# A change to a kernel

A Trainium2 kernel in raw Bass. Each change is traced through the code before it is run; then its result is given, and at the end why.

## The inputs

From the reference program:

~~~python
kernel_name = 'mk_vit_tower_cls_d1_tok_img512_d41d87'
~~~

The reference program's inputs, by name, type and shape:

~~~text
x: float32 [16, 32, 32, 29]
cls_tok: float32 [1, 1, 512]
L0_tok_W: float32 [29, 512]
L0_attn_log_lambda: float32 [128]
L0_attn_B: float32 [128, 512]
L0_attn_C: float32 [512, 128]
L0_attn_log_dt: float32 []
L0_ffn_Wa: float32 [3, 160, 160]
L0_ffn_ba: float32 [3, 160]
L0_ffn_Ws: float32 [3, 160, 160]
L0_ffn_bs: float32 [3, 160]
~~~

## The kernel

This version passes the check below. Parts that the changes do not touch are left out, as marked.

~~~python
import math
from contextlib import ExitStack
import numpy as np
import concourse.bass as bass
from concourse import mybir
F32 = mybir.dt.float32
F32R = mybir.dt.float32r
ALU = mybir.AluOpType
ACT = mybir.ActivationFunctionType
AX = mybir.AxisListType
def position_table(seq_len, d_model):
    position = np.arange(seq_len, dtype=np.float32)[:, None]
# ... lines 13 to 17 left out
def after(eng, sem, count):
    if isinstance(count, int) and count <= 0:
# ... lines 20 to 27 stand in the diff
    D = tok_w.shape[1]
    NS = B.shape[0]
    TOK = GRID_H * GRID_W
    TPG = 4
    GT = TPG * P
    TILES = TOK // P
    GROUPS = BATCH * TOK // GT
    DC = D // P
    BLK = 32
    NB = P // BLK
    RG = NS + BLK
    GE = Wa.shape[1]
    REM = GE - P
    EPS = 1e-5
    HALF = 0.5
    NIB_A, OPC_ADD, ALU_LO, OP_START = 0, 25, 16, 10
    IN_OP = OP_START + OPC_ADD
    X_OP = 80 + OPC_ADD
    FIELDS, NIB = 4, 16
    YC = X_OP + 2
    RESULT = 100
    OUT_LO, CARRY = 128, 160
    NFEAT = 9
    KF = 2 * 2 * NFEAT
    MAGIC = 1.5 * 2.0 ** 23
    assert D == 512 and NS == P and F <= BLK - 1 and TILES == 2 * TPG and REM == 32
    xf = x.rearrange("b h w f -> (b h w) f")
    pipes = ((Wa, ba), (Ws, bs))
    ctx = ExitStack()
    with ctx:
        def sb(name, shape, dt=F32):
            return ctx.enter_context(nc.sbuf_tensor(name, shape, dt))
        def sem(name):
            return ctx.enter_context(nc.semaphore(name))
        ident = sb("ident", [P, P])
        tri = sb("tri", [P, P])
        pe_sb = sb("pe_sb", [P, TILES, D])
        pe_state = sb("pe_state", [P, TILES, NS])
        pe_var = sb("pe_var", [P, TILES, BLK])
# ... lines 67 to 70 left out
        r_x = sb("r_x", [P, RG], F32R)
        CT = sb("CT", [P, D])
        w_feat = sb("w_feat", [KF, 8, P], F32R)
        w2_main = sb("w2_main", [P, 2, P])
# ... lines 75 to 82 stand in the diff
        carry_cls = sb("carry_cls", [P, 1])
        B_sb = sb("B_sb", [P, D])
        C_sb = sb("C_sb", [P, DC, P])
# ... lines 86 to 90 left out
        BW = sb("BW", [P, DC, RG])
        W4T = sb("W4T", [P, DC, P])
        peT = sb("peT", [P, 2, D])
# ... lines 94 to 102 left out
        top1 = sb("top1", [P, 2, GE])
        bot1 = sb("bot1", [REM, 2, GE])
        diag1 = sb("diag1", [P, P])
        spread1 = sb("spread1", [P, 2, P])
        top0 = sb("top0", [P, 2, GE])
        rem0 = sb("rem0", [P, GE])
        bias_main = sb("bias_main", [P, 2, 2])
        bias_rem = sb("bias_rem", [P, 2])
# ... lines 111 to 123 left out
        xT = sb("xT", [P, 2, GT], F32R)
        q_prod = sb("q_prod", [P, TPG, F])
        q_sum = sb("q_sum", [P, TPG])
        ve1 = sb("ve1", [P, TPG])
        sd1 = sb("sd1", [P, TPG])
        rs1 = sb("rs1", [P, 4, TPG])
        state_raw = sb("state_raw", [P, TPG, NS])
# ... lines 131 to 133 left out
        h1 = sb("h1", [P, 2, TPG, D])
        st2 = sb("st2", [P, TPG, 6])
        mv2 = sb("mv2", [P, TPG, 2])
        ve2 = sb("ve2", [P, TPG])
        sd2 = sb("sd2", [P, TPG])
        rs2 = sb("rs2", [P, 4, TPG])
# ... lines 140 to 142 left out
        first_hit = sb("first_hit", [P, TPG, FIELDS, NIB])
        hit_max = sb("hit_max", [P, TPG, FIELDS])
        hit_pos = sb("hit_pos", [P, TPG, FIELDS])
        marks = sb("marks", [P, TPG, 3])
        both = sb("both", [P, TPG, 2])
        masks = sb("masks", [P, 2, TPG, 2])
        active = sb("active", [P, 2, TPG])
        feat = sb("feat", [P, TPG, NFEAT], F32R)
        feat_rows = sb("feat_rows", [P, TPG, P], F32R)
# ... lines 152 to 158 stand in the diff
        res_up = sb("res_up", [P, TPG, 2])
        res_int = sb("res_int", [P, TPG, 2])
        is_hot = sb("is_hot", [P, TPG, 2, NIB])
        is_hot2 = sb("is_hot2", [P, TPG, 2, NIB])
        carry_out = sb("carry_out", [P, TPG])
        o_sb = sb("o_sb", [P, 2, TPG, D])
# ... lines 165 to 185 stand in the diff
        h_ready = [sem(f"h_ready{c}") for c in range(TPG)]
        h_added = [sem(f"h_added{c}") for c in range(TPG)]
        h_stat, h_aggr = sem("h_stat"), sem("h_aggr")
        v2 = [sem(f"v2_{n}") for n in range(5)]
        ve2_ready, sd2_ready, scale_ready = sem("ve2_ready"), sem("sd2_ready"), sem("scale_ready")
        y_done, hits_done, max_done, pos_done, op_hi_done, marks_done, both_done, masks_done, feat_done = (
            sem(n) for n in ("y_done", "hits_done", "max_done", "pos_done", "op_hi_done", "marks_done",
                             "both_done", "masks_done", "feat_done"))
# ... lines 194 to 200 stand in the diff
        block = ctx.enter_context(nc.Block())
        def load_x(eng, g, row, par):
            after(eng, x_split, g - 2)
            after(eng, v1[1], g - 2)
            eng.dma_start(x_in[:, par, :, :], xf[bass.ds(row, GT), :].rearrange("(c p) f -> p c f", p=P)
                          ).then_inc(x_loaded[par], 16)
        def store(eng, g, b, half, par):
            after(eng, o_done, g + 1)
            eng.dma_start(out[b, 1 + half * GT:1 + (half + 1) * GT, :].rearrange("(c p) d -> p c d", p=P),
                          o_sb[:, par, :, :]).then_inc(o_stored[par], 16)
# ... lines 211 to 223 stand in the diff
            store(sp, 1, 0, 0, 1)
            load_x(sp, 4, 3 * GT, 0)
            store(sp, 2, 0, 1, 0)
            with sp.Fori(1, BATCH - 1) as b:
                for half in range(2):
                    load_x(sp, 2 * b + 3 + half, (2 * b + 2 + half) * GT, 1 - half)
                    store(sp, 2 * b + 1 + half, b, half, 1 - half)
            store(sp, GROUPS - 1, BATCH - 1, 0, 1)
            store(sp, GROUPS, BATCH - 1, 1, 0)
            sp.wait_ge(o_stored[1], 16 * BATCH)
            sp.wait_ge(o_stored[0], 16 * (BATCH + 1))
        @block.gpsimd
        def _(pool):
            g = nc.gpsimd
# ... lines 238 to 243 stand in the diff
            g.affine_select(out=ident[:, :], in_=ident[:, :], compare_op=ALU.not_equal, fill=1.0, base=0,
                            pattern=[[-1, P]], channel_multiplier=1).then_inc(const_step, 1)
            g.affine_select(out=tri[:, :], in_=tri[:, :], compare_op=ALU.is_ge, fill=0.0, base=0,
                            pattern=[[1, P]], channel_multiplier=-1).then_inc(const_step, 1)
# ... lines 248 to 250 left out
            g.iota(nib_w[:, :, :], pattern=[[0, FIELDS], [-1, NIB]], base=NIB, channel_multiplier=0, **imp).then_inc(const_step, 1)
            g.iota(hot[:, :], pattern=[[1, NIB]], base=0, channel_multiplier=0, **imp).then_inc(const_step, 1)
            g.memset(x_parts[:, :, :, :, :].bitcast(F32), 0.0).then_inc(const_step, 1)
            g.memset(zf[:, :, :, :], 0.0).then_inc(const_step, 1)
# ... lines 255 to 260 stand in the diff
                after(pool, xT_ready, n["g"] - 2)
                parts, xin = x_parts[:, par, :, :, :], x_in[:, par, :, :]
                g.tensor_tensor(parts[:, :, 0, 0:F], xin, ones4[:, :].unsqueeze(2).to_broadcast([P, TPG, F]), ALU.mult).then_inc(x_hi, 1)
# ... lines 264 to 276 left out
        def _(act):
            a = nc.scalar
            act.dma_start(ll_col[:, 0:1], log_lambda.unsqueeze(1)).then_inc(ld_lam, 16)
# ... lines 280 to 304 stand in the diff
            act.wait_ge(su_v, SU_CLIP)
            a.activation(decayT[:, :], decayT[:, :], ACT.Exp).then_inc(su_a, 1)
            a.activation(inv_decay[:, :, :], inv_decay[:, :, :], ACT.Exp, scale=-1.0).then_inc(su_a, 1)
            act.wait_ge(su_v, SU_CLSVE)
            a.activation(cls_sd[:, :], cls_ve[:, :], ACT.Sqrt).then_inc(su_a, 1)
# ... lines 310 to 316 stand in the diff
                act.wait_ge(featT_ready, s + 1)
                a.copy(featT[:, 0:n], ps_T[0:KF, 0:n]).then_inc(featT_copied, 1)
            def relu(s, k):
# ... lines 320 to 326 stand in the diff
                a.copy(xT[:, par, :], ps_T[:, :]).then_inc(xT_copied, 1)
            def sqrt1(g):
                act.wait_ge(v1[3], g)
                a.activation(sd1[:, :], ve1[:, :], ACT.Sqrt).then_inc(sd1_ready, 1)
# ... lines 331 to 333 left out
            def scale_out(s, par, tiles, nstore, last):
                act.wait_ge(scale_ready, s + 1)
                after(act, o_stored[par], 16 * nstore)
                for c in tiles:
                    ins = a.activation(o_sb[:, par, c, :], h1[:, par, c, :], ACT.Identity,
                                       bias=out_bias[:, par, c:c + 1], scale=out_scale[:, par, c:c + 1])
                if last:
                    ins.then_inc(o_scaled, 1)
# ... lines 342 to 361 stand in the diff
            step(0, 0, 0)
# ... lines 363 to 370 left out
        def _(dve):
            v = nc.vector
            done = [0]
            def su(ins):
                done[0] += 1
                ins.then_inc(su_v, 1)
                dve.wait_ge(su_v, done[0])
# ... lines 378 to 450 left out
            su(v.tensor_tensor(r_x[64:P, :], r_all[64:P, :], r_hi[64:P, :].bitcast(F32), ALU.subtract))
            dve.wait_ge(su_t, TS_CLST)
# ... lines 453 to 459 stand in the diff
            dve.wait_ge(su_t, TS_CLSU)
            v.tensor_copy(stateT_cls[:, :], bank[1][:, 0:P])
# ... lines 462 to 468 left out
            v.tensor_copy(w_feat[:, 0:4, :], bank[6][0:KF, :].rearrange("p (m k) -> p m k", m=4))
            v.tensor_copy(w_feat[:, 4:8, :], bank[7][0:KF, :].rearrange("p (m k) -> p m k", m=4))
# ... lines 471 to 505 stand in the diff
                                                 inv_decay[:, tile0 + c, :], ALU.mult, ALU.mult)
# ... lines 507 to 549 stand in the diff
                for c in range(nt):
# ... lines 551 to 556 stand in the diff
                v.scalar_tensor_tensor(first_hit[:, T, :, :].rearrange("p c f k -> p c (f k)"), fields, HALF, weights,
# ... lines 558 to 576 stand in the diff
                dve.wait_ge(masks_done, n)
                v.tensor_tensor(active[:, par, T], masks[:, par, T, 0], masks[:, par, T, 1], ALU.add)
                dve.wait_ge(feat_done, n)
                after(dve, featT_ready, g)
                for m in range(2):
                    ins = v.tensor_tensor(
                        feat_rows[:, T, m * KF // 2:(m + 1) * KF // 2].rearrange("p c (d f) -> p c d f", d=2),
# ... lines 584 to 634 stand in the diff
            with dve.Fori(1, BATCH - 1) as b:
                step(2 * b + 1, 1)
# ... lines 637 to 642 stand in the diff
            tile = lambda c: slice(c * P, (c + 1) * P)
            count = [0]
            def su(ins):
                count[0] += 1
                ins.then_inc(su_t, 1)
# ... lines 648 to 664 left out
            assert count[0] == TS_R
            for c in range(DC):
# ... lines 667 to 685 stand in the diff
            su(ins)
            assert count[0] == TS_CLSU
            pe_.wait_ge(ld_f1, 16 * 8)
# ... lines 689 to 705 left out
            def early_x(g, par):
                pe_.wait_ge(x_split, g)
                after(pe_, featT_copied, g - 1)
                for c in range(TPG):
                    ins = t.transpose(ps_T[:, tile(c)], x_parts[:, par, c, :, :].rearrange("p n k -> p (n k)").bitcast(F32),
                                      ident[:, :])
# ... lines 712 to 725 stand in the diff
                for c in range(TPG):
                    ins = t.matmul(ps_scan[:, tile(c)], state_in[:, c, :], tri[:, :], start=True, stop=True)
                ins.then_inc(scan_ready, 1)
            def mid_h(g, par, c):
                if c == 0:
                    pe_.wait_ge(stateT_ready, g)
                if c >= 2:
                    pe_.wait_ge(h_added[c - 2], g)
                else:
                    after(pe_, h_added[c + 2], g - 1)
                t.matmul(ps_h[c % 2][:, :], xT[:, par, tile(c)], w_x[:, :], start=True, stop=False)
                t.matmul(ps_h[c % 2][:, :], stateT[:, par, tile(c)], CT[:, :], start=False, stop=True
                         ).then_inc(h_ready[c], 1)
# ... lines 739 to 750 left out
            def back_1(s, k, n):
                if k == 0:
                    pe_.wait_ge(featT_copied, s + 1)
                bank_free(s, k)
                t.matmul(ps_f[k % 2][:, 0:n], w_feat[:, k, :], featT[:, 0:n], start=True, stop=True).then_inc(f_ready[k], 1)
            def back_2(s, q, n):
# ... lines 757 to 762 left out
                pe_.wait_ge(f_relu[4], s + 1)
                t.matmul(o, w2_rem_main[:, q, :], hid1[:, 4, 0:n], start=False, stop=True).then_inc(f_ready[k], 1)
# ... lines 765 to 802 stand in the diff
            step(0, 0)
            step(1, 1)
            step(2, 0)
            with pe_.Fori(1, BATCH - 1) as b:
                step(2 * b + 1, 1)
# ... lines 808 to 813 stand in the diff
    import concourse.bacc as bacc
# ... lines 815 to 830 left out
~~~

## The check

Each version is built for the chip and then run in the instruction-level simulator with its race detector on. The run must end, and the outputs must be finite and agree with the reference within bounds. A version can fail by a data race, a semaphore race, a deadlock, NaN or inf, wrong values, a read of memory that it has not written, or a refusal by the build. The simulator fills memory that was never written with NaN and refuses most reads of bytes that still belong to an earlier tile. The race detector takes semaphore waits and drains, with what follows from them, as order. Queue order serves between TensorE's matmuls and transposes, except in the row-tile case below; on another engine it does not order a compute instruction's write after an earlier compute instruction's read, whatever the distance. It also counts as data races, when nothing orders them, two engines on one PSUM bank and 32-partition quadrant, reads included; two matmuls from different row tiles of one tiling mode into one bank and quadrant; and two Pool instructions in which different Q7 cores both read or both write the same 16 partitions, the cores being counted from each operand's start partition. A wait on an engine's compute instruction covers its earlier compute instructions. Most reads of SBUF or PSUM bytes last written under another tensor's name are refused, padding included.

## Change 1, to the kernel above

~~~diff
--- before.py
+++ after.py
@@ -20,8 +20,8 @@
         return
     eng.wait_ge(sem, count)
 SU_CENTRED, SU_CLIP, SU_CLSVE, SU_CLSN, SU_BW, SU_CLST, SU_PE, SU_CLSU, SU_ALL = 6, 12, 15, 23, 24, 29, 37, 38, 39
-CONSTS = 13
-TS_W, TS_C, TS_R, TS_CLST, TS_PE, TS_CLSU, TS_FFN, TS_CLSH = 1, 2, 3, 4, 4, 21, 22, 23
+CONSTS = 17
+TS_W, TS_C, TS_R, TS_CLST, TS_PE, TS_CLSU, TS_FFN, TS_CLSH = 1, 2, 3, 4, 4, 13, 14, 15
 def vit_layer(nc, x, cls_tok, tok_w, log_lambda, B, C, log_dt, Wa, ba, Ws, bs, pe, out):
     P = 128
     BATCH, GRID_H, GRID_W, F = x.shape
@@ -75,8 +75,9 @@
         w2_main_rem = sb("w2_main_rem", [P, 2, REM])
         w2_rem_main = sb("w2_rem_main", [P, 2, P])
         w2_rem = sb("w2_rem", [P, P])
-        w3 = sb("w3", [P, 3, 6])
-        b3 = sb("b3", [P, 6])
+        w3 = sb("w3", [P, 3, REM])
+        b3 = sb("b3", [3 * REM, 1])
+        pick3 = sb("pick3", [3 * REM, 6])
         nib_w = sb("nib_w", [P, FIELDS, NIB])
         hot = sb("hot", [P, NIB])
         ones4 = sb("ones4", [P, TPG])
@@ -152,7 +153,7 @@
         featT = sb("featT", [KF, GT], F32R)
         hid1 = sb("hid1", [P, 5, GT])
         hid2 = sb("hid2", [P, 3, GT])
-        y3 = sb("y3", [P, TPG, 6])
+        y3T = sb("y3T", [3 * REM, GT])
         y3m = sb("y3m", [P, TPG, 6])
         res = sb("res", [P, TPG, 3])
         res_c = sb("res_c", [P, TPG, 2])
@@ -165,21 +166,22 @@
         bank = [ctx.enter_context(nc.psum_tensor(f"bank{n}", [P, 512], F32)) for n in range(8)]
         ps_T, ps_small, ps_state, ps_scan = bank[0], bank[1], bank[2], bank[3]
         ps_h, ps_f = bank[4:6], bank[6:8]
-        ps_var = ps_small[:, 0:TPG * BLK].rearrange("p (c k) -> p c k", c=TPG)
-        ps_y = ps_small[:, 256:256 + TPG * 6].rearrange("p (c k) -> p c k", c=TPG)
-        state_v = ps_state[:, :].rearrange("p (c k) -> p c k", c=TPG)
+        u3 = ps_state[:, 0:3 * RG].rearrange("p (c k) -> p c k", c=3)
+        u1 = ps_small[:, 0:RG].unsqueeze(1)
+        ps_y = ps_small[:, 0:TPG * 6].rearrange("p (c k) -> p c k", c=TPG)
         ld_b, ld_w, ld_c, ld_pe, ld_lam, ld_cls = (sem(n) for n in ("ld_b", "ld_w", "ld_c", "ld_pe", "ld_lam", "ld_cls"))
         ld_f1, ld_f0, ld_f3 = sem("ld_f1"), sem("ld_f0"), sem("ld_f3")
         zeroed = sem("zeroed")
         const_step = sem("const_step")
         su_v = sem("su_v")
         su_a = sem("su_a")
+        su_tp = sem("su_tp")
         su_t = sem("su_t")
         spread_done = sem("spread_done")
         x_loaded = [sem("x_loaded0"), sem("x_loaded1")]
         x_hi = sem("x_hi")
         x_split, xT_ready, xT_copied = sem("x_split"), sem("xT_ready"), sem("xT_copied")
-        var_ready, var_read, state_ready, state_read = sem("var_ready"), sem("var_read"), sem("state_ready"), sem("state_read")
+        u_ready, var_read, state_read = sem("u_ready"), sem("var_read"), sem("state_read")
         v1 = [sem(f"v1_{n}") for n in range(8)]
         sd1_ready = sem("sd1_ready")
         state_scaled, scan_ready, carry_ready, stateT_ready = sem("state_scaled"), sem("scan_ready"), sem("carry_ready"), sem("stateT_ready")
@@ -194,7 +196,7 @@
         rows_ready, featT_ready, featT_copied = sem("rows_ready"), sem("featT_ready"), sem("featT_copied")
         f_ready = [sem(f"f_ready{k}") for k in range(8)]
         f_relu = [sem(f"f_relu{k}") for k in range(8)]
-        y3_ready, y3_read = sem("y3_ready"), sem("y3_read")
+        y3_parts, y3_copied, y3_ready = sem("y3_parts"), sem("y3_copied"), sem("y3_ready")
         p3 = [sem(f"p3_{n}") for n in range(8)]
         o_scaled, o_done = sem("o_scaled"), sem("o_done")
         o_stored = [sem("o_stored0"), sem("o_stored1")]
@@ -211,13 +213,35 @@
         @block.sync
         def _(sp):
             sp.dma_start(B_sb[:, :], B).then_inc(ld_b, 16)
-            sp.wait_ge(zeroed, 1)
+            sp.wait_ge(zeroed, 4)
             for n in range(NB):
                 sp.dma_start(W4[n * BLK:n * BLK + F, :], tok_w).then_inc(ld_w, 16)
             sp.dma_start(pe_sb[:, :, :], pe.rearrange("(c p) d -> p c d", p=P)).then_inc(ld_pe, 16)
             sp.dma_start(cls_sb[:, :], cls_tok[0, :, :].to_broadcast([P, D])).then_inc(ld_cls, 16)
             load_x(sp, 1, 0, 1)
             load_x(sp, 2, GT, 0)
+            for m, (w, bb) in enumerate(pipes):
+                sp.dma_start(top1[:, m, :], w[1, 0:P, :]).then_inc(ld_f1, 16)
+                sp.dma_start(bot1[:, m, :], w[1, P:GE, :]).then_inc(ld_f1, 16)
+                sp.dma_start(top0[:, m, :], w[0, 0:P, :]).then_inc(ld_f0, 16)
+                sp.dma_start(bias_main[:, :, m:m + 1], bb[0:2, 0:P].rearrange("l (p o) -> p l o", o=1),
+                             allow_slow_non_contiguous=True).then_inc(ld_f0, 16)
+            for q in range(2):
+                for m, (w, bb) in enumerate(pipes):
+                    r = slice(REM * (2 * q + m), REM * (2 * q + m + 1))
+                    sp.dma_start(diag1[r, r], w[1, P:GE, P:GE]).then_inc(ld_f1, 16)
+                    sp.dma_start(rem0[r, :], w[0, P:GE, :]).then_inc(ld_f0, 16)
+                    sp.dma_start(bias_rem[r, :].unsqueeze(2), bb[0:2, P:GE].rearrange("l (p o) -> p l o", o=1),
+                                 allow_slow_non_contiguous=True).then_inc(ld_f0, 16)
+            for m, (w, bb) in enumerate(pipes):
+                for o, row, q in ((0, RESULT, 0), (1, RESULT, 1), (2, RESULT + 1, 1)):
+                    col = 2 * o + m
+                    r = slice(REM * (2 * q + m), REM * (2 * q + m + 1))
+                    sp.dma_start(w3[:, q, col:col + 1], w[2, row, 0:P].unsqueeze(1),
+                                 allow_slow_non_contiguous=True).then_inc(ld_f3, 16)
+                    sp.dma_start(w3[r, 2, col:col + 1], w[2, row, P:GE].unsqueeze(1),
+                                 allow_slow_non_contiguous=True).then_inc(ld_f3, 16)
+                    sp.dma_start(b3[col:col + 1, :], bb[2, row:row + 1].unsqueeze(0)).then_inc(ld_f3, 16)
             sp.wait_ge(o_done, 1)
             sp.dma_start(out[:, 0, :], o_sb[0:BATCH, 0, 0, :]).then_inc(o_stored[0], 16)
             load_x(sp, 3, 2 * GT, 1)
@@ -238,6 +262,7 @@
             g.memset(W4[:, :], 0.0).then_inc(zeroed, 1)
             g.memset(diag1[:, :], 0.0).then_inc(zeroed, 1)
             g.memset(w3[:, :, :], 0.0).then_inc(zeroed, 1)
+            g.memset(b3[:, :], 0.0).then_inc(zeroed, 1)
             g.memset(ident[:, :], 0.0).then_inc(const_step, 1)
             g.memset(tri[:, :], 1.0).then_inc(const_step, 1)
             pool.wait_ge(const_step, 2)
@@ -255,6 +280,11 @@
             g.memset(spread1[:, :, :], 0.0).then_inc(const_step, 1)
             g.memset(ones4[:, :], 1.0).then_inc(const_step, 1)
             g.memset(feat_rows[:, :, :].bitcast(F32), 0.0).then_inc(const_step, 1)
+            g.memset(pick3[:, :], 0.0).then_inc(const_step, 1)
+            for k in range(3):
+                pool.wait_ge(const_step, CONSTS - 3 + k)
+                g.affine_select(out=pick3[:, :], in_=pick3[:, :], compare_op=ALU.not_equal, fill=1.0, base=-REM * k,
+                                pattern=[[-1, 6]], channel_multiplier=1).then_inc(const_step, 1)
             pool.wait_ge(const_step, CONSTS)
             def split_x(n, par):
                 after(pool, x_loaded[par], 16 * n["load"])
@@ -280,25 +310,6 @@
             act.dma_start(ll_row[:, :], log_lambda.unsqueeze(0).to_broadcast([P, NS])).then_inc(ld_lam, 16)
             act.dma_start(ll_col[:, 1:2], log_dt.unsqueeze(0).to_broadcast([P, 1])).then_inc(ld_lam, 16)
             act.dma_start(C_sb[:, :, :], C.rearrange("(c p) n -> p c n", p=P)).then_inc(ld_c, 16)
-            for m, (w, bb) in enumerate(pipes):
-                act.dma_start(top1[:, m, :], w[1, 0:P, :]).then_inc(ld_f1, 16)
-                act.dma_start(bot1[:, m, :], w[1, P:GE, :]).then_inc(ld_f1, 16)
-                act.dma_start(top0[:, m, :], w[0, 0:P, :]).then_inc(ld_f0, 16)
-                act.dma_start(bias_main[:, :, m:m + 1], bb[0:2, 0:P].rearrange("l (p o) -> p l o", o=1), allow_slow_non_contiguous=True).then_inc(ld_f0, 16)
-            act.wait_ge(zeroed, 3)
-            for q in range(2):
-                for m, (w, bb) in enumerate(pipes):
-                    r = slice(REM * (2 * q + m), REM * (2 * q + m + 1))
-                    act.dma_start(diag1[r, r], w[1, P:GE, P:GE]).then_inc(ld_f1, 16)
-                    act.dma_start(rem0[r, :], w[0, P:GE, :]).then_inc(ld_f0, 16)
-                    act.dma_start(bias_rem[r, :].unsqueeze(2), bb[0:2, P:GE].rearrange("l (p o) -> p l o", o=1), allow_slow_non_contiguous=True).then_inc(ld_f0, 16)
-            for m, (w, bb) in enumerate(pipes):
-                for o, row, q in ((0, RESULT, 0), (1, RESULT, 1), (2, RESULT + 1, 1)):
-                    col = 2 * o + m
-                    r = slice(REM * (2 * q + m), REM * (2 * q + m + 1))
-                    act.dma_start(w3[:, q, col:col + 1], w[2, row, 0:P].unsqueeze(1), allow_slow_non_contiguous=True).then_inc(ld_f3, 16)
-                    act.dma_start(w3[r, 2, col:col + 1], w[2, row, P:GE].unsqueeze(1), allow_slow_non_contiguous=True).then_inc(ld_f3, 16)
-                    act.dma_start(b3[:, col:col + 1], bb[2, row:row + 1].unsqueeze(0).to_broadcast([P, 1]), allow_slow_non_contiguous=True).then_inc(ld_f3, 16)
             act.wait_ge(ld_lam, 48)
             a.activation(ll_col[:, :], ll_col[:, :], ACT.Exp).then_inc(su_a, 1)
             a.activation(ll_row[:, :], ll_row[:, :], ACT.Exp).then_inc(su_a, 1)
@@ -310,7 +321,9 @@
             act.wait_ge(su_t, TS_C)
             a.copy(CT[:, :], bank[3][:, :]).then_inc(su_a, 1)
             for c in range(TILES):
-                act.wait_ge(su_t, TS_PE + 2 * c + 1)
+                act.wait_ge(su_tp, c + 1)
+                if c >= 2:
+                    act.wait_ge(su_t, TS_PE + c - 1)
                 a.copy(peT[:, c % 2, :], bank[4 + c % 2][:, :]).then_inc(su_a, 1)
             def copy_featT(s):
                 n = P if isinstance(s, int) and s == 0 else GT
@@ -320,7 +333,12 @@
                 n = P if isinstance(s, int) and s == 0 else GT
                 act.wait_ge(f_ready[k], s + 1)
                 dst = hid1[:, k, 0:n] if k < 5 else hid2[:, k - 5, 0:n]
-                a.activation(dst, ps_f[k % 2][:, 0:n], ACT.Relu).then_inc(f_relu[k], 1)
+                a.activation(dst, ps_f[k % 2][:, 0:n], ACT.Relu, bias=bias_rem[:, 1:2] if k == 7 else 0.0
+                             ).then_inc(f_relu[k], 1)
+            def copy_y3T(s):
+                n = P if isinstance(s, int) and s == 0 else GT
+                act.wait_ge(y3_parts, s + 1)
+                a.activation(y3T[:, 0:n], ps_small[0:3 * REM, 0:n], ACT.Identity, bias=b3[:, 0:1]).then_inc(y3_copied, 1)
             def copy_xT(g, par):
                 act.wait_ge(xT_ready, g)
                 after(act, h_ready[TPG - 1], g - 2)
@@ -342,20 +360,23 @@
             def step(s, par, nstore, early=True, mid=True):
                 cls = isinstance(s, int) and s == 0
                 copy_featT(s)
-                for k in range(5):
+                relu(s, 0)
+                relu(s, 1)
+                if early:
+                    copy_xT(s + 2, par)
+                for k in range(2, 5):
                     relu(s, k)
                 scale_out(s, par, range(1 if cls else 2), nstore, cls)
                 if early:
-                    copy_xT(s + 2, par)
+                    sqrt1(s + 2)
                 if mid:
                     sqrt2(s + 1, TPG)
                 relu(s, 5)
-                if early:
-                    sqrt1(s + 2)
                 if not cls:
                     scale_out(s, par, range(2, TPG), nstore, True)
                 relu(s, 6)
                 relu(s, 7)
+                copy_y3T(s)
             copy_xT(1, 1)
             sqrt1(1)
             sqrt2(0, 1)
@@ -453,7 +474,7 @@
             su(v.tensor_copy(clsT[:, :], bank[0][:, :]))
             assert done[0] == SU_CLST
             for c in range(TILES):
-                dve.wait_ge(su_t, TS_PE + 2 * c + 2)
+                dve.wait_ge(su_t, TS_PE + c + 1)
                 v.tensor_copy(pe_state[:, c, :], bank[6 + c % 2][:, 0:NS])
                 su(v.tensor_scalar(pe_var[:, c, :], bank[6 + c % 2][:, NS:RG], 2.0, None, ALU.mult))
             assert done[0] == SU_PE
@@ -471,35 +492,50 @@
             dve.wait_ge(su_t, TS_CLSH)
             su(v.tensor_tensor(h1[:, 0, 0, :], bank[2][:, :], cls_sb[:, :], ALU.add))
             assert done[0] == SU_ALL
-            def rstd(sems, n, t, sd, ve, nt):
-                v.reciprocal(t[:, 0, 0:nt], sd).then_inc(sems[0], 1)
-                dve.wait_ge(sems[0], n)
-                v.tensor_tensor(t[:, 1, 0:nt], t[:, 0, 0:nt], t[:, 0, 0:nt], ALU.mult).then_inc(sems[1], 1)
-                dve.wait_ge(sems[1], n)
-                v.scalar_tensor_tensor(t[:, 2, 0:nt], t[:, 1, 0:nt], -0.5, ve, ALU.mult, ALU.mult).then_inc(sems[2], 1)
-                dve.wait_ge(sems[2], n)
-                v.scalar_tensor_tensor(t[:, 3, 0:nt], t[:, 2, 0:nt], 1.5, t[:, 0, 0:nt], ALU.add, ALU.mult
-                                       ).then_inc(sems[3], 1)
-                dve.wait_ge(sems[3], n)
-            def early_a(g, par, tile0):
-                dve.wait_ge(var_ready, g)
-                v.tensor_tensor(q_prod[:, :, :], ps_var[:, :, 0:F], pe_var[:, tile0:tile0 + TPG, 0:F], ALU.add
+            def u_1(g, tile0):
+                dve.wait_ge(u_ready, g)
+                v.tensor_tensor(q_prod[:, 0:3, :], u3[:, :, NS:NS + F], pe_var[:, tile0:tile0 + 3, 0:F], ALU.add)
+                v.tensor_tensor(q_prod[:, 3:4, :], u1[:, :, NS:NS + F], pe_var[:, tile0 + 3:tile0 + 4, 0:F], ALU.add
                                 ).then_inc(var_read, 1)
+            def u_2(g, par):
                 dve.wait_ge(var_read, g)
                 v.tensor_tensor(q_prod[:, :, :], q_prod[:, :, :], x_in[:, par, :, :], ALU.mult).then_inc(v1[1], 1)
+            def u_3(g):
                 dve.wait_ge(v1[1], g)
                 v.reduce_sum(q_sum[:, :], q_prod[:, :, :], axis=AX.X).then_inc(v1[0], 1)
+            def u_4(g, tile0):
                 dve.wait_ge(v1[0], g)
                 v.scalar_tensor_tensor(ve1[:, :], q_sum[:, :], 1.0 / D, var_pe[:, tile0:tile0 + TPG, 1], ALU.mult, ALU.add
                                        ).then_inc(v1[2], 1)
+            def u_5(g):
                 dve.wait_ge(v1[2], g)
                 v.tensor_scalar(ve1[:, :], ve1[:, :], 0.0, EPS, ALU.max, ALU.add).then_inc(v1[3], 1)
-                dve.wait_ge(state_ready, g)
-                v.tensor_tensor(state_raw[:, :, :], state_v, pe_state[:, tile0:tile0 + TPG, :], ALU.add
+            def u_state(g, tile0):
+                v.tensor_tensor(state_raw[:, 3:4, :], u1[:, :, 0:NS], pe_state[:, tile0 + 3:tile0 + 4, :], ALU.add)
+                v.tensor_tensor(state_raw[:, 0:3, :], u3[:, :, 0:NS], pe_state[:, tile0:tile0 + 3, :], ALU.add
                                 ).then_inc(state_read, 1)
-                dve.wait_ge(sd1_ready, g)
-                dve.wait_ge(state_read, g)
-                rstd(v1[4:8], g, rs1, sd1[:, :], ve1[:, :], TPG)
+            def newton(k, sems, n, t, sd, ve, nt):
+                if k:
+                    dve.wait_ge(sems[k - 1], n)
+                if k == 0:
+                    ins = v.reciprocal(t[:, 0, 0:nt], sd)
+                elif k == 1:
+                    ins = v.tensor_tensor(t[:, 1, 0:nt], t[:, 0, 0:nt], t[:, 0, 0:nt], ALU.mult)
+                elif k == 2:
+                    ins = v.scalar_tensor_tensor(t[:, 2, 0:nt], t[:, 1, 0:nt], -0.5, ve, ALU.mult, ALU.mult)
+                else:
+                    ins = v.scalar_tensor_tensor(t[:, 3, 0:nt], t[:, 2, 0:nt], 1.5, t[:, 0, 0:nt], ALU.add, ALU.mult)
+                ins.then_inc(sems[k], 1)
+            def newton1(k, g):
+                if k == 0:
+                    dve.wait_ge(sd1_ready, g)
+                newton(k, v1[4:8], g, rs1, sd1[:, :], ve1[:, :], TPG)
+            def newton2(k, g, nt):
+                if k == 0:
+                    dve.wait_ge(sd2_ready, g + 1)
+                newton(k, v2[0:4], g + 1, rs2, sd2[:, 0:nt], ve2[:, 0:nt], nt)
+            def u_scale(g, tile0):
+                dve.wait_ge(v1[7], g)
                 after(dve, scan_ready, g - 1)
                 for c in range(TPG):
                     ins = v.scalar_tensor_tensor(state_in[:, c, :], state_raw[:, c, :], rs1[:, 3, c:c + 1],
@@ -507,43 +543,39 @@
                 ins.then_inc(state_scaled, 1)
             def early_b(g, par, tile0):
                 start = carry_cls[:, 0:1] if par else carry[:, 1, TPG - 1:TPG]
+                after(dve, h_ready[TPG - 1], g - 2)
                 dve.wait_ge(scan_ready, g)
                 v.tensor_tensor_scan(carry[:, par, :], ones4[:, :], ps_scan[:, P - 1:GT:P], start, ALU.mult, ALU.add
                                      ).then_inc(carry_ready, 1)
-                dve.wait_ge(carry_ready, g)
-                after(dve, h_ready[TPG - 1], g - 2)
                 for c in range(TPG):
+                    if c == 1:
+                        dve.wait_ge(carry_ready, g)
                     ins = v.scalar_tensor_tensor(stateT[:, par, c * P:(c + 1) * P], ps_scan[:, c * P:(c + 1) * P],
                                                  start if c == 0 else carry[:, par, c - 1:c],
                                                  decayT[:, (tile0 + c) * P:(tile0 + c + 1) * P], ALU.add, ALU.mult)
                 ins.then_inc(stateT_ready, 1)
-            def mid_h(g, par, tile0):
-                after(dve, o_scaled, g - 1)
-                for c in range(TPG):
-                    dve.wait_ge(h_ready[c], g)
-                    v.tensor_tensor(h1[:, par, c, :], ps_h[c % 2][:, :], pe_sb[:, tile0 + c, :], ALU.add
-                                    ).then_inc(h_added[c], 1)
-                    if c:
-                        v.bn_stats(st2[:, c - 1, :], h1[:, par, c - 1, :])
-                    if c < TPG - 1:
-                        dve.wait_ge(h_added[c], g)
-                dve.wait_ge(h_added[TPG - 1], g)
-                v.bn_stats(st2[:, TPG - 1, :], h1[:, par, TPG - 1, :]).then_inc(h_stat, 1)
-            def mid_f(g, par, nt, first):
-                n, T = g + 1, slice(0, nt)
-                if first:
-                    v.bn_stats(st2[:, 0, :], h1[:, par, 0, :]).then_inc(h_aggr, 1)
-                    dve.wait_ge(h_aggr, 1)
-                else:
-                    dve.wait_ge(h_stat, g)
-                v.memset(feat[:, T, NFEAT - 1:NFEAT].bitcast(F32), 1.0)
+            def h_add(g, par, tile0, c):
+                if c == 0:
+                    after(dve, o_scaled, g - 1)
+                dve.wait_ge(h_ready[c], g)
+                v.tensor_tensor(h1[:, par, c, :], ps_h[c % 2][:, :], pe_sb[:, tile0 + c, :], ALU.add
+                                ).then_inc(h_added[c], 1)
+            def h_bn(g, par, c):
+                dve.wait_ge(h_added[c], g)
+                ins = v.bn_stats(st2[:, c, :], h1[:, par, c, :])
+                if c == TPG - 1:
+                    ins.then_inc(h_stat, 1)
+            def h_aggregate(g, nt):
+                v.memset(feat[:, 0:nt, NFEAT - 1:NFEAT].bitcast(F32), 1.0)
                 for c in range(nt):
                     ins = v.bn_aggr(mv2[:, c, :], st2[:, c, :])
                 ins.then_inc(v2[4], 1)
-                dve.wait_ge(v2[4], n)
-                v.tensor_scalar(ve2[:, T], mv2[:, T, 1], EPS, None, ALU.add).then_inc(ve2_ready, 1)
-                dve.wait_ge(sd2_ready, n)
-                rstd(v2[0:4], n, rs2, sd2[:, T], ve2[:, T], nt)
+            def h_eps(g, nt):
+                dve.wait_ge(v2[4], g + 1)
+                v.tensor_scalar(ve2[:, 0:nt], mv2[:, 0:nt, 1], EPS, None, ALU.add).then_inc(ve2_ready, 1)
+            def h_norm(g, par, nt):
+                T = slice(0, nt)
+                dve.wait_ge(v2[3], g + 1)
                 v.tensor_scalar(out_scale[:, par, T], rs2[:, 3, T], 1.0, None, ALU.add)
                 v.scalar_tensor_tensor(out_bias[:, par, T], mv2[:, T, 0], -1.0, rs2[:, 3, T], ALU.mult, ALU.mult
                                        ).then_inc(scale_ready, 1)
@@ -551,6 +583,8 @@
                     ins = v.tensor_scalar(y[:, c, :], h1[:, par, c, 0:YC], mv2[:, c, 0:1], rs2[:, 3, c:c + 1],
                                           ALU.subtract, ALU.mult)
                 ins.then_inc(y_done, 1)
+            def features(g, par, nt):
+                n, T = g + 1, slice(0, nt)
                 dve.wait_ge(y_done, n)
                 fields = y[:, T, ALU_LO:ALU_LO + FIELDS * NIB]
                 weights = nib_w[:, :, :].rearrange("p f k -> p (f k)").unsqueeze(1).to_broadcast([P, nt, FIELDS * NIB])
@@ -558,19 +592,19 @@
                                        ALU.is_gt, ALU.mult).then_inc(hits_done, 1)
                 v.tensor_scalar(marks[:, T, :], y[:, T, 0:3], HALF, None, ALU.is_gt).then_inc(marks_done, 1)
                 v.tensor_copy(feat[:, T, 4:8:2], y[:, T, X_OP:X_OP + 2]).then_inc(op_hi_done, 1)
+                dve.wait_ge(hits_done, n)
+                v.reduce_max(hit_max[:, T, :], first_hit[:, T, :, :], axis=AX.X).then_inc(max_done, 1)
                 dve.wait_ge(marks_done, n)
                 v.tensor_tensor(both[:, T, :], marks[:, T, 1:3], marks[:, T, 0:1].to_broadcast([P, nt, 2]), ALU.mult
                                 ).then_inc(both_done, 1)
-                dve.wait_ge(hits_done, n)
-                v.reduce_max(hit_max[:, T, :], first_hit[:, T, :, :], axis=AX.X).then_inc(max_done, 1)
+                dve.wait_ge(op_hi_done, n)
+                v.tensor_tensor(feat[:, T, 5:8:2], y[:, T, X_OP:X_OP + 2], feat[:, T, 4:8:2].bitcast(F32), ALU.subtract)
+                dve.wait_ge(max_done, n)
+                v.tensor_scalar(hit_pos[:, T, :], hit_max[:, T, :], -1.0, float(NIB), ALU.mult, ALU.add
+                                ).then_inc(pos_done, 1)
                 dve.wait_ge(both_done, n)
                 v.tensor_copy(masks[:, par, T, 0], both[:, T, 0])
                 v.tensor_tensor(masks[:, par, T, 1], both[:, T, 1], both[:, T, 0], ALU.is_gt).then_inc(masks_done, 1)
-                dve.wait_ge(max_done, n)
-                v.tensor_scalar(hit_pos[:, T, :], hit_max[:, T, :], -1.0, float(NIB), ALU.mult, ALU.add
-                                ).then_inc(pos_done, 1)
-                dve.wait_ge(op_hi_done, n)
-                v.tensor_tensor(feat[:, T, 5:8:2], y[:, T, X_OP:X_OP + 2], feat[:, T, 4:8:2].bitcast(F32), ALU.subtract)
                 dve.wait_ge(pos_done, n)
                 v.scalar_tensor_tensor(feat[:, T, 0:4], hit_max[:, T, :], 0.0, hit_pos[:, T, :], ALU.is_gt, ALU.mult
                                        ).then_inc(feat_done, 1)
@@ -584,51 +618,111 @@
                         feat[:, T, :].bitcast(F32).unsqueeze(2).to_broadcast([P, nt, 2, NFEAT]),
                         masks[:, par, T, m:m + 1].unsqueeze(3).to_broadcast([P, nt, 2, NFEAT]), ALU.mult)
                 ins.then_inc(rows_ready, 1)
-            def back(s, par, nt):
+            def k_step(k, s, par, nt):
                 n, T = s + 1, slice(0, nt)
-                dve.wait_ge(y3_ready, n)
-                v.tensor_tensor(y3[:, T, :], ps_y[:, T, :], b3[:, :].unsqueeze(1).to_broadcast([P, nt, 6]), ALU.add
-                                ).then_inc(y3_read, 1)
-                dve.wait_ge(y3_read, n)
-                v.tensor_tensor(y3m[:, T, :].rearrange("p c (o m) -> p c o m", m=2),
-                                y3[:, T, :].rearrange("p c (o m) -> p c o m", m=2),
-                                masks[:, par, T, :].unsqueeze(2).to_broadcast([P, nt, 3, 2]), ALU.mult).then_inc(p3[0], 1)
-                dve.wait_ge(p3[0], n)
-                v.tensor_tensor(res[:, T, :], y3m[:, T, 0:6:2], y3m[:, T, 1:6:2], ALU.add).then_inc(p3[1], 1)
-                dve.wait_ge(p3[1], n)
-                v.tensor_scalar(res_c[:, T, :], res[:, T, 0:2], 0.0, float(NIB - 1), ALU.max, ALU.min).then_inc(p3[2], 1)
-                v.tensor_scalar(carry_out[:, T], res[:, T, 2], HALF, None, ALU.is_gt)
-                dve.wait_ge(p3[2], n)
-                v.tensor_scalar(res_up[:, T, :], res_c[:, T, :], MAGIC, None, ALU.add).then_inc(p3[3], 1)
-                dve.wait_ge(p3[3], n)
-                v.tensor_scalar(res_int[:, T, :], res_up[:, T, :], -MAGIC, None, ALU.add).then_inc(p3[4], 1)
-                dve.wait_ge(p3[4], n)
-                v.tensor_tensor(is_hot[:, T, :, :],
-                                hot[:, :].unsqueeze(1).unsqueeze(1).to_broadcast([P, nt, 2, NIB]),
-                                res_int[:, T, :].unsqueeze(3).to_broadcast([P, nt, 2, NIB]), ALU.is_equal).then_inc(p3[5], 1)
-                dve.wait_ge(p3[5], n)
-                v.scalar_tensor_tensor(is_hot2[:, T, :, :].rearrange("p c o k -> p c (o k)"),
-                                       is_hot[:, T, :, :].rearrange("p c o k -> p c (o k)"), 2.0,
-                                       active[:, par, T].unsqueeze(2).to_broadcast([P, nt, 2 * NIB]),
-                                       ALU.mult, ALU.mult).then_inc(p3[6], 1)
-                dve.wait_ge(p3[6], n)
-                dve.wait_ge(o_scaled, n)
-                lo = o_sb[:, par, T, OUT_LO:CARRY]
-                v.tensor_tensor(lo, lo, is_hot2[:, T, :, :].rearrange("p c o k -> p c (o k)"), ALU.add)
-                hi = o_sb[:, par, T, CARRY]
-                v.tensor_tensor(hi, hi, carry_out[:, T], ALU.add).then_inc(o_done, 1)
+                if k == 0:
+                    dve.wait_ge(y3_ready, n)
+                    ins = v.tensor_tensor(y3m[:, T, :].rearrange("p c (o m) -> p c o m", m=2),
+                                          ps_y[:, T, :].rearrange("p c (o m) -> p c o m", m=2),
+                                          masks[:, par, T, :].unsqueeze(2).to_broadcast([P, nt, 3, 2]), ALU.mult)
+                    ins.then_inc(p3[0], 1)
+                    return
+                dve.wait_ge(p3[k - 1], n)
+                if k == 1:
+                    ins = v.tensor_tensor(res[:, T, :], y3m[:, T, 0:6:2], y3m[:, T, 1:6:2], ALU.add)
+                elif k == 2:
+                    ins = v.tensor_scalar(res_c[:, T, :], res[:, T, 0:2], 0.0, float(NIB - 1), ALU.max, ALU.min)
+                elif k == 3:
+                    v.tensor_scalar(carry_out[:, T], res[:, T, 2], HALF, None, ALU.is_gt)
+                    ins = v.tensor_scalar(res_up[:, T, :], res_c[:, T, :], MAGIC, None, ALU.add)
+                elif k == 4:
+                    ins = v.tensor_scalar(res_int[:, T, :], res_up[:, T, :], -MAGIC, None, ALU.add)
+                elif k == 5:
+                    ins = v.tensor_tensor(is_hot[:, T, :, :],
+                                          hot[:, :].unsqueeze(1).unsqueeze(1).to_broadcast([P, nt, 2, NIB]),
+                                          res_int[:, T, :].unsqueeze(3).to_broadcast([P, nt, 2, NIB]), ALU.is_equal)
+                elif k == 6:
+                    ins = v.scalar_tensor_tensor(is_hot2[:, T, :, :].rearrange("p c o k -> p c (o k)"),
+                                                 is_hot[:, T, :, :].rearrange("p c o k -> p c (o k)"), 2.0,
+                                                 active[:, par, T].unsqueeze(2).to_broadcast([P, nt, 2 * NIB]),
+                                                 ALU.mult, ALU.mult)
+                else:
+                    dve.wait_ge(o_scaled, n)
+                    lo = o_sb[:, par, T, OUT_LO:CARRY]
+                    v.tensor_tensor(lo, lo, is_hot2[:, T, :, :].rearrange("p c o k -> p c (o k)"), ALU.add)
+                    hi = o_sb[:, par, T, CARRY]
+                    v.tensor_tensor(hi, hi, carry_out[:, T], ALU.add).then_inc(o_done, 1)
+                    return
+                ins.then_inc(p3[k], 1)
             def step(s, par, early=True, mid=True):
-                mid_tile, early_tile = TPG * par, TPG * (1 - par)
-                if mid:
-                    mid_h(s + 1, 1 - par, mid_tile)
-                    mid_f(s + 1, 1 - par, TPG, False)
-                if early:
-                    early_a(s + 2, par, early_tile)
-                    early_b(s + 2, par, early_tile)
-                back(s, par, 1 if isinstance(s, int) and s == 0 else TPG)
-            early_a(1, 1, 0)
+                cls = isinstance(s, int) and s == 0
+                nt_before = 1 if isinstance(s, int) and s == 1 else TPG
+                mt, et, mp = TPG * par, TPG * (1 - par), 1 - par
+                k = lambda n: None if cls else k_step(n, s - 1, 1 - par, nt_before)
+                if not mid:
+                    for n in range(8):
+                        k(n)
+                    return
+                h_add(s + 1, mp, mt, 0)
+                k(0)
+                h_add(s + 1, mp, mt, 1)
+                k(1)
+                h_bn(s + 1, mp, 0)
+                k(2)
+                h_bn(s + 1, mp, 1)
+                k(3)
+                h_add(s + 1, mp, mt, 2)
+                k(4)
+                h_bn(s + 1, mp, 2)
+                k(5)
+                h_add(s + 1, mp, mt, 3)
+                k(6)
+                if early:
+                    u_1(s + 2, et)
+                h_bn(s + 1, mp, 3)
+                k(7)
+                if early:
+                    u_2(s + 2, par)
+                dve.wait_ge(h_stat, s + 1)
+                h_aggregate(s + 1, TPG)
+                if early:
+                    u_3(s + 2)
+                h_eps(s + 1, TPG)
+                if early:
+                    u_4(s + 2, et)
+                    u_state(s + 2, et)
+                    u_5(s + 2)
+                newton2(0, s + 1, TPG)
+                for n in range(1, 4):
+                    if early:
+                        newton1(n - 1, s + 2)
+                    newton2(n, s + 1, TPG)
+                if early:
+                    newton1(3, s + 2)
+                h_norm(s + 1, mp, TPG)
+                if early:
+                    u_scale(s + 2, et)
+                features(s + 1, mp, TPG)
+                if early:
+                    early_b(s + 2, par, et)
+            u_1(1, 0)
+            u_2(1, 1)
+            u_3(1)
+            u_4(1, 0)
+            u_5(1)
+            u_state(1, 0)
+            for n in range(4):
+                newton1(n, 1)
+            u_scale(1, 0)
+            v.bn_stats(st2[:, 0, :], h1[:, 0, 0, :]).then_inc(h_aggr, 1)
+            dve.wait_ge(h_aggr, 1)
+            h_aggregate(0, 1)
+            h_eps(0, 1)
+            for n in range(4):
+                newton2(n, 0, 1)
+            h_norm(0, 0, 1)
+            features(0, 0, 1)
             early_b(1, 1, 0)
-            mid_f(0, 0, 1, True)
             step(0, 0)
             step(1, 1)
             step(2, 0)
@@ -637,6 +731,8 @@
                 step(2 * b + 2, 0)
             step(GROUPS - 1, 1, early=False)
             step(GROUPS, 0, early=False, mid=False)
+            for n in range(8):
+                k_step(n, GROUPS, 0, TPG)
         @block.tensor
         def _(pe_):
             t = nc.tensor
@@ -667,19 +763,21 @@
                 ins = t.transpose(bank[0][:, tile(c)], cls_n[:, tile(c)], ident[:, :])
             su(ins)
             assert count[0] == TS_CLST == TS_PE
-            for k in range(TILES):
-                if k >= 2:
-                    pe_.wait_ge(su_a, 6 + k - 1)
-                for c in range(DC):
-                    ins = t.transpose(bank[4 + k % 2][:, tile(c)], pe_sb[:, k, tile(c)], ident[:, :])
-                su(ins)
-                pe_.wait_ge(su_a, 6 + k + 1)
-                if k >= 2:
-                    pe_.wait_ge(su_v, SU_CLST + k - 1)
-                for c in range(DC):
-                    ins = t.matmul(bank[6 + k % 2][:, 0:RG], peT[:, k % 2, tile(c)], BW[:, c, :],
-                                   start=(c == 0), stop=(c == DC - 1))
-                su(ins)
+            for k in range(TILES + 1):
+                if k < TILES:
+                    if k >= 2:
+                        pe_.wait_ge(su_a, 6 + k - 1)
+                    for c in range(DC):
+                        ins = t.transpose(bank[4 + k % 2][:, tile(c)], pe_sb[:, k, tile(c)], ident[:, :])
+                    ins.then_inc(su_tp, 1)
+                if k >= 1:
+                    pe_.wait_ge(su_a, 6 + k)
+                    if k >= 3:
+                        pe_.wait_ge(su_v, SU_CLST + k - 2)
+                    for c in range(DC):
+                        ins = t.matmul(bank[6 + (k - 1) % 2][:, 0:RG], peT[:, (k - 1) % 2, tile(c)], BW[:, c, :],
+                                       start=(c == 0), stop=(c == DC - 1))
+                    su(ins)
             pe_.wait_ge(su_v, SU_CLST)
             for c in range(DC):
                 ins = t.matmul(bank[1][:, 0:P], BW[:, c, 0:NS], clsT[:, tile(c)], start=(c == 0), stop=(c == DC - 1))
@@ -712,14 +810,12 @@
                 ins.then_inc(xT_ready, 1)
             def early_u(g, par):
                 pe_.wait_ge(xT_copied, g)
-                after(pe_, y3_read, g - 2)
+                after(pe_, state_read, g - 1)
+                after(pe_, p3[0], g - 2)
                 for c in range(TPG):
-                    ins = t.matmul(ps_var[:, c, :], xT[:, par, tile(c)], r_x[:, NS:RG], start=True, stop=True)
-                ins.then_inc(var_ready, 1)
-                after(pe_, state_read, g - 1)
-                for c in range(TPG):
-                    ins = t.matmul(state_v[:, c, :], xT[:, par, tile(c)], r_x[:, 0:NS], start=True, stop=True)
-                ins.then_inc(state_ready, 1)
+                    ins = t.matmul(u3[:, c, :] if c < 3 else ps_small[:, 0:RG], xT[:, par, tile(c)], r_x[:, :],
+                                   start=True, stop=True)
+                ins.then_inc(u_ready, 1)
             def early_s(g):
                 pe_.wait_ge(state_scaled, g)
                 after(pe_, stateT_ready, g - 1)
@@ -765,38 +861,52 @@
             def back_2r(s, n):
                 bank_free(s, 7)
                 o = ps_f[1][:, 0:n]
-                t.matmul(o, w_feat[:, 7, :], featT[:, 0:n], start=True, stop=False)
+                t.matmul(o, w2_rem[:, :], hid1[:, 4, 0:n], start=True, stop=False)
                 for k in range(4):
-                    t.matmul(ps_f[1][REM * k:REM * (k + 1), 0:n], w2_main_rem[:, k % 2, :], hid1[:, k, 0:n],
-                             start=False, stop=False)
-                t.matmul(o, w2_rem[:, :], hid1[:, 4, 0:n], start=False, stop=True).then_inc(f_ready[7], 1)
-            def back_3(s, nt, early_g):
+                    ins = t.matmul(ps_f[1][REM * k:REM * (k + 1), 0:n], w2_main_rem[:, k % 2, :], hid1[:, k, 0:n],
+                                   start=False, stop=True)
+                ins.then_inc(f_ready[7], 1)
+            def back_3(s, n, early_g):
                 pe_.wait_ge(f_relu[7], s + 1)
-                after(pe_, y3_read, s)
-                after(pe_, var_read, early_g)
+                after(pe_, state_read, early_g)
+                after(pe_, p3[0], s)
+                for k in range(3):
+                    ins = t.matmul(ps_small[REM * k:REM * (k + 1), 0:n], w3[:, k, :], hid2[:, k, 0:n], start=True, stop=True)
+                ins.then_inc(y3_parts, 1)
+            def back_4(s, nt):
+                pe_.wait_ge(y3_copied, s + 1)
                 for c in range(nt):
-                    for k in range(3):
-                        ins = t.matmul(ps_y[:, c, :], hid2[:, k, tile(c)], w3[:, k, :], start=(k == 0), stop=(k == 2))
+                    ins = t.matmul(ps_y[:, c, :], y3T[:, tile(c)], pick3[:, :], start=True, stop=True)
                 ins.then_inc(y3_ready, 1)
             def step(s, par, early=True, mid=True):
                 cls = isinstance(s, int) and s == 0
                 nt, n = (1, P) if cls else (TPG, GT)
                 back_f(s, nt)
+                if mid:
+                    mid_h(s + 1, 1 - par, 0)
+                if not cls:
+                    back_4(s - 1, 1 if isinstance(s, int) and s == 1 else TPG)
                 back_1(s, 0, n)
-                for c in range(TPG):
-                    back_1(s, c + 1, n)
-                    if mid:
-                        mid_h(s + 1, 1 - par, c)
+                back_1(s, 1, n)
                 if early:
                     early_x(s + 2, par)
+                if mid:
+                    mid_h(s + 1, 1 - par, 1)
+                back_1(s, 2, n)
+                if mid:
+                    mid_h(s + 1, 1 - par, 2)
+                back_1(s, 3, n)
+                if mid:
+                    mid_h(s + 1, 1 - par, 3)
+                back_1(s, 4, n)
+                if early:
+                    early_u(s + 2, par)
                 back_2(s, 0, n)
-                if early:
-                    early_u(s + 2, par)
                 back_2(s, 1, n)
+                if early:
+                    early_s(s + 2)
                 back_2r(s, n)
-                if early:
-                    early_s(s + 2)
-                back_3(s, nt, s + 2 if early else GROUPS)
+                back_3(s, n, s + 2 if early else GROUPS)
             early_x(1, 1)
             early_u(1, 1)
             early_s(1)
@@ -808,6 +918,7 @@
                 step(2 * b + 2, 0)
             step(GROUPS - 1, 1, early=False)
             step(GROUPS, 0, early=False, mid=False)
+            back_4(GROUPS, TPG)
 _INS = ["x", "cls_tok", "L0_tok_W", "L0_attn_log_lambda", "L0_attn_B", "L0_attn_C", "L0_attn_log_dt",
         "L0_ffn_Wa", "L0_ffn_ba", "L0_ffn_Ws", "L0_ffn_bs"]
 def kernel(**inputs):
~~~

### Trace

1. The diff, in order.
 - Constants: CONSTS 17; TS_CLSU, TS_FFN, TS_CLSH 13, 14, 15.
 - Buffers: w3 [P,3,32], b3 [96,1], pick3 [96,6], y3T [96,512]; y3 goes.
 - PSUM: u3 in bank 2 columns 0..479, u1 in bank 1 columns 0..159, ps_y in bank 1 columns 0..23.
 - Semaphores: su_tp, u_ready, y3_parts, y3_copied added; var_ready, state_ready, y3_read gone.
 - SP takes the FFN loads from ScalarE and waits `zeroed` 4.
 - Pool: b3 memset, pick3 memset and three selects.
 - ScalarE: peT waits, relu 7 bias, copy_y3T, new step order.
 - VectorE: split into small pieces; the result steps `k_step` for group s-1 are spread through step s.
 - TensorE: setup pipelined, early_u joined, back_2r and back_3 changed, back_4 for s-1 in step s, early_x moved to after back_1(1).

2. Pool constants: 13 earlier increments and the memset give 14. The selects wait 14, 15, 16 and end at 17 = CONSTS. Select k fills 1.0 where p - 32k - col = 0, so pick3[32k+col, col] = 1 and sums three row blocks. `g.memset(b3` raises zeroed to 4, which SP waits before loading b3 rows 0..5. Closed.

3. Setup counts: su_t goes 4, eight matmul groups to 12, CLSU at 13. ScalarE's copy of c=2 waits su_t 5, the end of matmul group 0, the last reader of peT[0]. TensorE k=2 waits su_a 7, the copy of k=0 out of bank 4. Matmul group 2 (k=3) waits su_v 30, the evacuation of tile 0 from bank 6. VectorE waits su_t 5 for tile 0. At k=8 only matmul group 7 runs, on su_a 14. These agree.

4. Moved loads: ld_f1 receives 2+2+4 = 8 increments of 16, matching `pe_.wait_ge(ld_f1, 16 * 8)`. They follow load_x of groups 1 and 2, whose `after` counts are -1 and 0. These loads block on nothing but zeroed.

5. Relu 7 bias: is an unmasked bias wrong? The row blocks of hid2[:,2] are separate per (q, m), w3 column 2o+m reads only rows of its own m, and `y3m` multiplies by the mask of m. An inactive pipe's bias is removed there. back_2r starts with a full 128-column matmul, start=True, and each 32-row product accumulates after it. The lines that build w_feat and wait for ld_f0 and ld_f3 are left out.

6. Bank 1: early_u(g) waits state_read g-1 and p3[0] g-2; at g=4 this covers the reads of u for group 3 and of ps_y for group 1. back_3(2) waits state_read 4, incremented on the last u read, and p3[0] 2. back_4 waits y3_copied. No overlap of engines in bank 1 or 2 is seen.

7. VectorE data order: u_scale no longer waits state_read. In a step, u_state precedes u_5, whose v1[3] leads to sqrt1 and sd1_ready, which newton1(0) waits. In the prologue the reciprocal follows u_state and v1[4] is waited. Both cover state_raw. masks[par] is rewritten in features only after k(1) waited p3[0]. Closed.

8. Cross-engine progress, step 0. TensorE: back_f(0), mid_h(1,0), back_1 0 and 1, early_x(2). Group 2 was loaded without a wait. VectorE step 0 has cls true, so every `k(n)` is None; it does h_add(1, 0..3), the u steps for 2, features(1), early_b(2). TensorE ends with back_3(0). ScalarE ends with copy_y3T(0), y3_copied 1. So after step 0, o_done is still 0: its only increment is in `k_step(7, ...)`, and the one for group 0 is now in VectorE step 1.

9. Who needs o_done? SP runs `sp.wait_ge(o_done, 1)`, then the cls store, and only then `load_x(sp, 3, 2 * GT, 1)`. Can group 3 be loaded before step 1 needs it? TensorE step(1, 1) issues back_f(1), mid_h(2, 0, 0), back_4(0), back_1(1, 0), back_1(1, 1), then `early_x(s + 2, par)` = early_x(3, 1). Its first line is `pe_.wait_ge(x_split, g)`, that is x_split >= 3. The split of group 3 starts with `after(pool, x_loaded[par], 16 * n["load"])`; x_loaded[1] holds 16 from group 1 and gets its second 16 only from the load of group 3. The line that increments x_split is left out, but it follows the split of loaded data. TensorE therefore stands until SP passes o_done 1.

10. Can VectorE reach k(7) of group 0 meanwhile? VectorE step(1, 1): `h_add(s + 1, mp, mt, 0)` waits h_ready[0] >= 2, given by mid_h(2, 0, 0), already issued. `k(0)` waits y3_ready 1 from back_4(0), also issued. Next is `h_add(s + 1, mp, mt, 1)`, with `dve.wait_ge(h_ready[c], g)`: h_ready[1] >= 2. Its first increment came from mid_h of group 1 in TensorE step 0. The second comes from `mid_h(s + 1, 1 - par, 1)` in step 1, which stands after early_x(3). VectorE stops there, with k(1) to k(7) unissued.

11. Does some other path break the circle? o_done is incremented nowhere else in the printed code. load_x(3) stands nowhere else. h_ready[1] is incremented only by mid_h. The circle is: SP waits o_done 1 (VectorE k(7)); VectorE waits h_ready[1] 2 (TensorE mid_h after early_x); TensorE waits x_split 3 (Pool split); Pool waits the load of group 3 (SP, behind its o_done wait). The TensorE reorder described by the Trainium skill's tensor engine page moves only LDWEIGHTS, while matmuls stay in program order, so mid_h cannot pass early_x. In the earlier version `back(0, ...)` closed VectorE step 0 itself, so o_done reached 1 without needing group 3.

12. The same shape recurs: load_x(4) is behind store(1), which waits o_done 2, now in VectorE step 2 after h_add(3, 1..3), behind early_x(4). It is met later.

13. Weighing: counts, banks and bias hold up in the printed lines. The four-way wait of step 11 depends on no timing and occurs in step 1, before any output past step 0 exists. A hang is forecast, in every schedule, with x_split stuck at 2 and o_done at 0.

Verdict before the run: it deadlocks (chance of passing: 3 in 100).

### Result

The version deadlocked.

~~~text
DeadlockException: Deadlock detected!
simulate(): machine quiescent with 17 timeline(s) still parked — deadlock:
  core 0 I-101: parked on SemWait { wait: SyncWait { sync_type: semaphore, id: 196, ant_name: Some("o_done"), wait_mode: sem_ge_imm, wait_value: Some(1), wait_reg: None }, receive_overhead_ns: 0 }
  core 0 I-1749: parked on SemWait { wait: SyncWait { sync_type: semaphore, id: 119, ant_name: Some("x_split"), wait_mode: sem_ge_imm, wait_value: Some(3), wait_reg: None }, receive_overhead_ns: 12 }
  core 0 I-214: parked on SemWait { wait: SyncWait { sync_type: semaphore, id: 117, ant_name: Some("x_loaded1"), wait_mode: sem_ge_imm, wait_value: Some(32), wait_reg: None }, receive_overhead_ns: 8 }
  core 0 I-345: parked on SemWait { wait: SyncWait { sync_type: semaphore, id: 120, ant_name: Some("xT_ready"), wait_mode: sem_ge_imm, wait_value: Some(3), wait_reg: None }, receive_overhead_ns: 4 }
  core 0 I-916: parked on SemWait { wait: SyncWait { sync_type: semaphore, id: 139, ant_name: Some("h_ready1"), wait_mode: sem_ge_imm, wait_value: Some(2), wait_reg: None }, receive_overhead_ns: 7 }
[cut]
~~~

## Trying a fix

Steps 9 to 11 found it: o_done at 1, x_split at 3, x_loaded1 at 32 and h_ready1 at 2 are that circle. Step 12's recurrence is mended too, as is load 5 behind store 2: each load of group g must precede the store of g - 3.

~~~diff
--- before.py
+++ after.py
@@ -243,14 +243,15 @@
                                  allow_slow_non_contiguous=True).then_inc(ld_f3, 16)
                     sp.dma_start(b3[col:col + 1, :], bb[2, row:row + 1].unsqueeze(0)).then_inc(ld_f3, 16)
+            load_x(sp, 3, 2 * GT, 1)
             sp.wait_ge(o_done, 1)
             sp.dma_start(out[:, 0, :], o_sb[0:BATCH, 0, 0, :]).then_inc(o_stored[0], 16)
-            load_x(sp, 3, 2 * GT, 1)
+            load_x(sp, 4, 3 * GT, 0)
             store(sp, 1, 0, 0, 1)
-            load_x(sp, 4, 3 * GT, 0)
-            store(sp, 2, 0, 1, 0)
             with sp.Fori(1, BATCH - 1) as b:
-                for half in range(2):
-                    load_x(sp, 2 * b + 3 + half, (2 * b + 2 + half) * GT, 1 - half)
-                    store(sp, 2 * b + 1 + half, b, half, 1 - half)
+                load_x(sp, 2 * b + 3, (2 * b + 2) * GT, 1)
+                store(sp, 2 * b, b - 1, 1, 0)
+                load_x(sp, 2 * b + 4, (2 * b + 3) * GT, 0)
+                store(sp, 2 * b + 1, b, 0, 1)
+            store(sp, GROUPS - 2, BATCH - 2, 1, 0)
             store(sp, GROUPS - 1, BATCH - 1, 0, 1)
             store(sp, GROUPS, BATCH - 1, 1, 0)
~~~

Load s + 2 now stands before the store of group s - 1, whose o_done comes in VectorE step s. Load g waits only x_split and v1[1] at g - 2, both reached earlier. Each group is still loaded and stored once, in the same order per parity. The new index b - 1 and faults that the deadlock hid, in bank 1 or the left-out lines, are the risks; they weigh little against the closed circle. Chance of passing: 80 in 100.

The patched version passed the check.

The run confirms that the circle is gone and that no fault hidden behind it stops the check. It also accepts the index `b - 1` in `store(sp, 2 * b, b - 1, 1, 0)`. The run is of the simulator; the patched version was not run on a chip. The patch cures the fault and keeps every part of the change. No run tested the loop's reordering apart from the move of load 3.

## Why change 1 failed

The rule comes from the code: each engine stops at its wait, and here the waits form a circle. Before the change, `back(0, ...)` ended VectorE step 0, and step 0 needs only groups 1 and 2, loaded ahead. Load 3 can go first because it needs only `x_split` 1 and `v1[1]` 1. A chip running the failing program would hang too (not run).

The trace in hindsight. The forecast was right, with the right cause. Steps 9 to 11 decided it, and the message confirms their values. Step 9 rested on a left-out line, the increment of `x_split`; the parked wait for 3 confirms it. Step 5 leaves the waits on `ld_f0` and `ld_f3` and the building of `w_feat` unseen; the patched version passed with them unchanged. Step 12's recurrence was not reached in the failing run; the patched version lacks it, because `load_x(sp, 4, 3 * GT, 0)` now precedes `store(sp, 1, 0, 0, 1)`.

To carry over. When a software pipeline moves a stage's completing increment into the next step, check each queue that waits for it before issuing a load, and follow whether the step that now holds the increment needs that load first.
